# Attention-body matmul slot schedule (PV and odd products), and placement of the router-weight split and router-logit waits around the output-projection and FFN phases

A Trainium2 kernel in raw Bass, reviewed for correctness before it was run.

## The reference

~~~python
import numpy as np
import jax
import jax.numpy as jnp
def _softmax(x, axis=-1):
    return jax.nn.softmax(x, axis=axis)
def _gelu(x):
    return jax.nn.gelu(x, approximate=True)
def _silu(x):
    return jax.nn.silu(x)
def _sigmoid(x):
    return jax.nn.sigmoid(x)
def _layernorm(x, axis=-1, eps=1e-05):
    m = jnp.mean(x, axis=axis, keepdims=True)
    v = jnp.var(x, axis=axis, keepdims=True)
    return (x - m) / jnp.sqrt(v + eps)
def _scatter_add(tgt, idx, src, axis=0):
    return tgt.at[idx].add(src)
def _segment_sum(src, seg, n):
    return jax.ops.segment_sum(src, seg, n)
kernel_name = 'mk_seq_postln_d1_jaxref_r8_b9e803'
def setup_inputs(seed: int=0):
    np.random.seed(seed)
    _w = jnp.asarray
    def _L0_attn_setup():
        import math
        import jax, jax.numpy as jnp
        import numpy as np
        NUM_HEADS = 16
        HEAD_SIZE = 64
        HIDDEN = 128
        ROPE_BASE = 10000.0
        def _rope_cos_sin(seq_len, dim, dtype):
            inv_freq = 1.0 / ROPE_BASE ** (jnp.arange(0, dim, 2, dtype=jnp.float32) / dim)
            t = jnp.arange(seq_len, dtype=jnp.float32)
            freqs = jnp.einsum('s,d->sd', t, inv_freq)
            emb = jnp.concatenate([freqs, freqs], axis=-1)
            return (jnp.cos(emb).astype(dtype), jnp.sin(emb).astype(dtype))
        def _rotate_half(x):
            half = x.shape[-1] // 2
            return jnp.concatenate([-x[..., half:], x[..., :half]], axis=-1)
        def _apply_rope(q, k):
            cos, sin = _rope_cos_sin(q.shape[-2], q.shape[-1], q.dtype)
            q = q * cos + _rotate_half(q) * sin
            k = k * cos + _rotate_half(k) * sin
            return (q, k)
        key = jax.random.key(seed)
        ks = jax.random.split(key, 9)
        B, S = (2, 512)
        dt = jnp.bfloat16
        lim_in = 1.0 / math.sqrt(HIDDEN)
        inp = {'input_embeds': jax.random.normal(ks[0], (B, S, HIDDEN), dtype=dt), 'Wq': jax.random.uniform(ks[1], (NUM_HEADS * HEAD_SIZE, HIDDEN), dtype=dt, minval=-lim_in, maxval=lim_in), 'bq': jnp.zeros((NUM_HEADS * HEAD_SIZE,), dtype=dt), 'Wk': jax.random.uniform(ks[2], (NUM_HEADS * HEAD_SIZE, HIDDEN), dtype=dt, minval=-lim_in, maxval=lim_in), 'bk': jnp.zeros((NUM_HEADS * HEAD_SIZE,), dtype=dt), 'Wv': jax.random.uniform(ks[3], (NUM_HEADS * HEAD_SIZE, HIDDEN), dtype=dt, minval=-lim_in, maxval=lim_in), 'bv': jnp.zeros((NUM_HEADS * HEAD_SIZE,), dtype=dt), 'Wo': jax.random.uniform(ks[4], (HIDDEN, NUM_HEADS * HEAD_SIZE), dtype=dt, minval=-lim_in, maxval=lim_in), 'bo': jnp.zeros((HIDDEN,), dtype=dt)}
        return inp
    _L0_attn_in = _L0_attn_setup()
    def _L0_ffn_setup():
        import jax, jax.numpy as jnp
        import numpy as np
        N_EXPERTS = 8
        TOP_K = 2
        D_MODEL = 128
        HIDDEN = 512
        ROUTED_H = 128
        BATCH, SEQ = (2, 512)
        key = jax.random.key(seed)
        ks = jax.random.split(key, 8)
        std = 0.02
        return {'x': jax.random.normal(ks[0], (BATCH, SEQ, D_MODEL), dtype=jnp.float32), 'w12': std * jax.random.normal(ks[1], (N_EXPERTS, 2 * ROUTED_H, D_MODEL), dtype=jnp.float32), 'w3': std * jax.random.normal(ks[2], (N_EXPERTS, D_MODEL, ROUTED_H), dtype=jnp.float32), 'shared_w1': std * jax.random.normal(ks[3], (HIDDEN, D_MODEL), dtype=jnp.float32), 'shared_w2': std * jax.random.normal(ks[4], (HIDDEN, D_MODEL), dtype=jnp.float32), 'shared_w3': std * jax.random.normal(ks[5], (D_MODEL, HIDDEN), dtype=jnp.float32), 'router_w': std * jax.random.normal(ks[6], (N_EXPERTS, D_MODEL), dtype=jnp.float32), 'expert_bias': jnp.zeros((N_EXPERTS,), dtype=jnp.float32)}
    _L0_ffn_in = _L0_ffn_setup()
    _d = {'L0_attn_input_embeds': _L0_attn_in['input_embeds'], 'L0_attn_Wq': _L0_attn_in['Wq'], 'L0_attn_bq': _L0_attn_in['bq'], 'L0_attn_Wk': _L0_attn_in['Wk'], 'L0_attn_bk': _L0_attn_in['bk'], 'L0_attn_Wv': _L0_attn_in['Wv'], 'L0_attn_bv': _L0_attn_in['bv'], 'L0_attn_Wo': _L0_attn_in['Wo'], 'L0_attn_bo': _L0_attn_in['bo'], 'L0_ffn_w12': _L0_ffn_in['w12'], 'L0_ffn_w3': _L0_ffn_in['w3'], 'L0_ffn_shared_w1': _L0_ffn_in['shared_w1'], 'L0_ffn_shared_w2': _L0_ffn_in['shared_w2'], 'L0_ffn_shared_w3': _L0_ffn_in['shared_w3'], 'L0_ffn_router_w': _L0_ffn_in['router_w'], 'L0_ffn_expert_bias': _L0_ffn_in['expert_bias']}
    _x0 = _d['L0_attn_input_embeds']
    _d['L0_attn_input_embeds'] = jax.random.normal(jax.random.fold_in(jax.random.key(seed), 1), (4, 1024, 128), dtype=_x0.dtype)
    del _x0
    return _d
def reference(L0_attn_input_embeds, L0_attn_Wq, L0_attn_bq, L0_attn_Wk, L0_attn_bk, L0_attn_Wv, L0_attn_bv, L0_attn_Wo, L0_attn_bo, L0_ffn_w12, L0_ffn_w3, L0_ffn_shared_w1, L0_ffn_shared_w2, L0_ffn_shared_w3, L0_ffn_router_w, L0_ffn_expert_bias):
    def _L0_attn_ref(input_embeds, Wq, bq, Wk, bk, Wv, bv, Wo, bo):
        import math
        import jax, jax.numpy as jnp
        import numpy as np
        NUM_HEADS = 16
        HEAD_SIZE = 64
        HIDDEN = 128
        ROPE_BASE = 10000.0
        def _rope_cos_sin(seq_len, dim, dtype):
            inv_freq = 1.0 / ROPE_BASE ** (jnp.arange(0, dim, 2, dtype=jnp.float32) / dim)
            t = jnp.arange(seq_len, dtype=jnp.float32)
            freqs = jnp.einsum('s,d->sd', t, inv_freq)
            emb = jnp.concatenate([freqs, freqs], axis=-1)
            return (jnp.cos(emb).astype(dtype), jnp.sin(emb).astype(dtype))
        def _rotate_half(x):
            half = x.shape[-1] // 2
            return jnp.concatenate([-x[..., half:], x[..., :half]], axis=-1)
        def _apply_rope(q, k):
            cos, sin = _rope_cos_sin(q.shape[-2], q.shape[-1], q.dtype)
            q = q * cos + _rotate_half(q) * sin
            k = k * cos + _rotate_half(k) * sin
            return (q, k)
        B, S, _ = input_embeds.shape
        q = input_embeds @ Wq.T + bq
        k = input_embeds @ Wk.T + bk
        v = input_embeds @ Wv.T + bv
        def split_heads(x):
            return x.reshape(B, S, NUM_HEADS, HEAD_SIZE).transpose(0, 2, 1, 3)
        q, k, v = (split_heads(q), split_heads(k), split_heads(v))
        q, k = _apply_rope(q, k)
        scale = 1.0 / math.sqrt(HEAD_SIZE)
        scores = jnp.einsum('bhqd,bhkd->bhqk', q, k) * scale
        attn = jax.nn.softmax(scores, axis=-1)
        out = jnp.einsum('bhqk,bhkd->bhqd', attn, v)
        out = out.transpose(0, 2, 1, 3).reshape(B, S, NUM_HEADS * HEAD_SIZE)
        return out @ Wo.T + bo
    def _L0_ffn_ref(x, w12, w3, shared_w1, shared_w2, shared_w3, router_w, expert_bias):
        import jax, jax.numpy as jnp
        import numpy as np
        N_EXPERTS = 8
        TOP_K = 2
        D_MODEL = 128
        HIDDEN = 512
        ROUTED_H = 128
        BATCH, SEQ = (2, 512)
        b, s, d = x.shape
        xf = x.reshape(-1, d)
        shared = jax.nn.silu(xf @ shared_w1.T) * (xf @ shared_w2.T) @ shared_w3.T
        scores = jax.nn.sigmoid(xf @ router_w.T)
        _, top_idx = jax.lax.top_k(scores + expert_bias, TOP_K)
        mask = jax.nn.one_hot(top_idx, N_EXPERTS, dtype=xf.dtype).sum(axis=-2)
        gates = scores * mask
        h12 = jnp.einsum('td,ehd->teh', xf, w12)
        h1, h2 = jnp.split(h12, 2, axis=-1)
        h = jax.nn.silu(h1) * h2 * gates[:, :, None]
        routed = jnp.einsum('teh,edh->td', h, w3)
        return (shared + routed).reshape(b, s, d)
    x = L0_attn_input_embeds
    x = _layernorm(x + _L0_attn_ref(x, L0_attn_Wq, L0_attn_bq, L0_attn_Wk, L0_attn_bk, L0_attn_Wv, L0_attn_bv, L0_attn_Wo, L0_attn_bo), axis=-1)
    x = _layernorm(x + _L0_ffn_ref(x, L0_ffn_w12, L0_ffn_w3, L0_ffn_shared_w1, L0_ffn_shared_w2, L0_ffn_shared_w3, L0_ffn_router_w, L0_ffn_expert_bias), axis=-1)
    return x
_drawn_inputs = setup_inputs
def setup_inputs(seed=0):
    import zlib
    import numpy as np
    out = dict(_drawn_inputs(seed))
    spreads = {'L0_attn_bq': (0.0, 0.8),
     'L0_attn_bk': (0.0, 0.8),
     'L0_attn_bv': (0.0, 0.1),
     'L0_attn_bo': (0.0, 0.1),
     'L0_ffn_expert_bias': (0.0, 0.8)}
    factors = {'L0_attn_Wq': 3.03,
     'L0_attn_Wk': 2.989,
     'L0_ffn_w12': 8.0,
     'L0_ffn_w3': 8.0,
     'L0_ffn_shared_w1': 4.851,
     'L0_ffn_shared_w2': 4.829,
     'L0_ffn_shared_w3': 4.841,
     'L0_ffn_router_w': 8.0}
    for name, (base, spread) in spreads.items():
        noise = np.random.default_rng([zlib.crc32(name.encode()), seed]).standard_normal(out[name].shape)
        drawn = base * np.exp(spread * noise) if base else spread * noise
        out[name] = jnp.asarray(drawn.astype(out[name].dtype))
    for name, factor in factors.items():
        out[name] = (out[name] * factor).astype(out[name].dtype)
    return out
~~~

## The kernel before

This version passed the check below.

Parts that the change does not touch are left out, as marked.

~~~python
from contextlib import ExitStack
import numpy as np
import concourse.bass as bass
from concourse import mybir
F32 = mybir.dt.float32
F32R = mybir.dt.float32r
BF16 = mybir.dt.bfloat16
ALU = mybir.AluOpType
ACT = mybir.ActivationFunctionType
AX = mybir.AxisListType
P = 128
NB, S, D = 4, 1024, 128
NH, DH = 16, 64
PAIRS = NH // 2
NT = NB * S // P
KT = S // P
NE, FH = 8, 128
NSH = 4
NBLK = NE + NSH
GT = 4
NG = NT // GT
EPS = 1e-5
LOWEST = 3e38
SCALE = DH ** -0.5
BODIES = NB * PAIRS // 2
LEAD = 12
SPLIT_AT = (3, 3)
PBUF = 8
HALF = 512
PRO_EVACS = 6
CHAIN = NE + 3
BODY_EVACS = 16
EVAC_AT = 0
PV_AT = {4: (0,), 5: (1, 2), 7: (3, 4, 5)}
PV_LATE = {1: (6, 7)}
ODD = ({0: ('q', 0), 2: ('q', 1), 4: ('k', 0), 5: ('k', 1), 10: ('m', 0)}, {2: ('v', 0), 4: ('v', 1), 10: ('m', 0)})
V_SLOT = 1
SC = 0
ORDER = ((0, 2, 1), (1, 0, 2))
def odd_products(t, last):
    kept = {kind: True for kind in "qkvm"}
    if last:
        kept["q"] = kept["k"] = False
        if t >= V_SLOT + 2 - 0 or t == 2:
            kept["v"] = False
        if t == 3:
            kept["v"] = kept["m"] = False
    return {s: x for s, x in ODD[t % 2].items() if kept[x[0]]}
def is_static(x):
    return isinstance(x, int)
def build(nc, a, out):
    ctx = ExitStack()
    with ctx:
        def sb(name, shape, dt):
            return ctx.enter_context(nc.sbuf_tensor(name, shape, dt))
        def sem(name):
            return ctx.enter_context(nc.semaphore(name))
        ARENA = NT * NH * DH
        arena = sb("arena", [P, ARENA + NH * DH], BF16)
        attn_t = arena[:, 0:ARENA].rearrange("p (t c) -> p t c", t=NT)
        arena_f = arena[:, 0:ARENA].bitcast(F32)
        hid = arena_f[:, 0:2 * NBLK * 512].rearrange("p (g c t) -> p g c t", g=2, c=NBLK)
        sum2 = arena_f[:, 2 * NBLK * 512:2 * NBLK * 512 + 2 * GT * D].rearrange("p (g t d) -> p g t d", g=2, t=GT)
        raw_rw = sb("raw_rw", [P, NE], F32)
        xT = sb("xT", [P, NB * S], BF16)
        x1 = xT[:].rearrange("p (t d) -> p t d", t=NT)
        xtok = sb("xtok", [P, NT, D], BF16)
        wqkv = sb("wqkv", [P, 3, NH * DH], BF16)
        wq, wk, wv = (wqkv[:, k, :] for k in range(3))
        bq = sb("bq", [P, PAIRS], BF16)
        bk = sb("bk", [P, PAIRS], BF16)
        bqf = sb("bqf", [P, PAIRS], F32)
        bkf = sb("bkf", [P, PAIRS], F32)
        bv = sb("bv", [1, NH * DH], BF16)
        bo = sb("bo", [1, D], BF16)
        wo = sb("wo", [P, PAIRS, D], BF16)
        w3 = wqkv[:].rearrange("p a n -> p (a n)").bitcast(F32).rearrange("p (b d) -> p b d", b=NBLK)
        w_hi = sb("w_hi", [P, 2 * NBLK, FH], F32R)
        w_lo = sb("w_lo", [P, 2 * NBLK, FH], F32R)
        rw = sb("rw", [P, 3, NE], BF16)
        rw_rest = sb("rw_rest", [P, 2, NE], F32)
        ebias = sb("ebias", [P, NE], F32)
        order = sb("order", [P, NE], F32)
        cos = sb("cos", [P, S], BF16)
        sin = sb("sin", [P, S], BF16)
        ident = sb("ident", [P, P], BF16)
        ones = sb("ones", [1, P], BF16)
        eps = sb("eps", [P, GT], F32)
        power = sb("power", [P, GT], F32)
        qk_aug = sb("qk_aug", [P, 2, 2, 2, S], BF16)
        q_aug, k_aug = qk_aug[:, :, :, 0, :], qk_aug[:, :, :, 1, :]
        qk_raw = sb("qk_raw", [P, 2, S], BF16)
        qk_swap = sb("qk_swap", [P, 2, S], BF16)
        qk_cos = sb("qk_cos", [P, 2, S], BF16)
        qk_rope = sb("qk_rope", [P, 2, S], BF16)
        vt = sb("vt", [P, 2, KT, 2, DH + 1], BF16)
        prob = sb("prob", [P, PBUF, HALF], BF16)
        nmax = sb("nmax", [P, 2, KT], F32)
        nmax_hl = sb("nmax_hl", [P, 2, 2 * KT], BF16)
        nmax_t = sb("nmax_t", [2 * KT, P], BF16)
        o_sum = sb("o_sum", [P, 2, KT, DH + 1], F32)
        recip = sb("recip", [P, 2, KT], F32)
        aug_f = qk_aug[:].rearrange("p a b k s -> p (a b k s)").bitcast(F32)
        raw_w = sb("raw_w", [P, 2 * NBLK, FH], F32)
        sum1 = sb("sum1", [P, GT, D], F32)
        attn_tr = qk_raw
        stat = sb("stat", [P, GT, 6], F32)
        spacer = sb("spacer", [P, 1], F32)
        mv = sb("mv", [P, GT, 2], F32)
        var = sb("var", [P, GT], F32)
        rstd = sb("rstd", [P, GT], F32)
        shift = sb("shift", [P, GT], F32)
        x1T = sb("x1T", [P, NB * S], F32R)
        x1Tb = qk_cos[:].rearrange("p a s -> p (a s)")
        sig, sel, sig1, gate = (
            qk_rope[:].rearrange("p a s -> p (a s)").bitcast(F32)[:, NT * NE * k:NT * NE * (k + 1)]
            .rearrange("p (t e) -> p t e", t=NT) for k in range(4))
        marks, hot1, hot2 = (aug_f[:, NT * NE * k:NT * NE * (k + 1)].rearrange("p (t e) -> p t e", t=NT)
                             for k in range(3))
        top = aug_f[:, 3 * NT * NE:3 * NT * NE + NT]
        silu = prob[:].rearrange("p a s -> p (a s)").bitcast(F32)[:, 0:1024].rearrange("p (a s) -> p a s", a=2)
        acc = sb("acc", [P, 2, D], F32)
        pS = ctx.enter_context(nc.psum_tensor("pS", [P, 2, 512], F32))
        pY = ctx.enter_context(nc.psum_tensor("pY", [P, 2, 512], F32))
        ring = ctx.enter_context(nc.psum_tensor("ring", [P, 2, 1024], F32))
        pY_all = pY[:].rearrange("p a n -> p (a n)")
        odd = pY[:, 1, :]
        o_view = pY[:, 0, 0:4 * (DH + 1)].rearrange("p (q c) -> p q c", q=4)
        projected = [pY[:, 0, 0:D], pY[:, 1, 0:D], pS[:, 1, 0:D], pY[:, 1, 0:D]]
        logits = pY[:, 0, D:D + NT * NE]
        odd_m = pY[0:2 * KT, 1, 0:P // 2].bitcast(BF16)
        ld_q = sem("ld_q")
        ld_qk = sem("ld_qk")
        ld_v = sem("ld_v")
        ld_rope = sem("ld_rope")
        ld_w = sem("ld_w")
        ld_b = sem("ld_b")
        ld_w3 = sem("ld_w3")
        ld_id = sem("ld_id")
        aug_zero = sem("aug_zero")
        memz = [sem("zeros_even"), sem("zeros_odd")]
        consts = sem("consts")
        bias_f = sem("bias_f")
        score_full = sem("score_full")
        max_done = sem("max_done")
        misc_full = sem("misc_full")
        misc_done = sem("misc_done")
        st_full = sem("st_full")
        exp_done = sem("exp_done")
        pv_done = sem("pv_done")
        rec_done = sem("rec_done")
        out_copied = sem("out_copied")
        scaled = sem("scaled")
        hi_done = sem("hi_done")
        hl_done = sem("hl_done")
        mrow_in = sem("mrow_in")
        swap_in = sem("swap_in")
        aug_in = [sem("aug_in_first"), sem("aug_in_second")]
# ... lines 159 to 163 left out
        w_split = sem("w_split")
        r_split = sem("r_split")
        tr_full = sem("tr_full")
        tr_done = sem("tr_done")
# ... lines 168 to 178 left out
        logit_full = sem("logit_full")
        eneg_done = sem("eneg_done")
        rt = sem("rt")
        h_full = sem("h_full")
# ... lines 183 to 189 left out
        BLOCKS = [(0, 64), (32, 96)]
        MROW = [32, 0]
        ZROW = 34
        @block.sync
        def _(sp):
# ... lines 195 to 227 left out
            def load_later(t):
                part = slice(t * NBLK // 2, (t + 1) * NBLK // 2)
                sp.dma_start(raw_w[:, part, :], a["w_upT"][:, part, :]).then_inc(ld_w, 16)
                for to, name in ([(xtok, "xtok")], [(wo, "woT"), (bo, "bo")], [(raw_rw, "rwT"), (ebias, "ebias")],
                                 [(order, "order")])[t]:
                    sp.dma_start(to[:], a[name]).then_inc(ld_b, 16)
# ... lines 234 to 267 left out
        def _(pe):
# ... lines 269 to 320 left out
                if m % KT == 0:
                    pe.wait_ge(aug_in[m // KT], 32)
                for half in range(2):
                    score_mm(m % 2, 0, m // KT, m % KT, half)
            pe.wait_ge(ld_qk, 64)
            def body(j, last=False):
                evacs = j * BODY_EVACS + PRO_EVACS
                for t in range(4):
                    g = j * 4 + t
                    par, h = t // 2, t % 2
                    extra = odd_products(t, last)
                    for s in range(16):
                        qh, kt = s // 8, s % 8
                        e = g * 16 + s
                        begin = is_static(j) and j == 0 and t == 0
                        if s == 0:
                            pe.wait_ge(mrow_in, g * 16 + 16)
                        if not (begin and s < 2):
                            pe.wait_ge(exp_done, e - 1)
                        pe.matmul(pS[:, s % 2, :], k_aug[:, par, h, kt * P:kt * P + P],
                                  q_aug[:, par, h, qh * HALF:qh * HALF + HALF],
                                  start=True, stop=True).then_inc(st_full, 1)
                        def scores():
                            m = 8 * t + s // 2 + LEAD
                            if s % 2 == SC and not (last and m >= 32):
                                t1 = (m // 8) % 4
                                if m % 8 == 0:
                                    pe.wait_ge(aug_in[t1 % 2], (j * 2 + m // 16) * 48 + 32)
                                pe.wait_ge(max_done, j * 32 + m - 1)
                                for half in range(2):
                                    score_mm(m % 2, t1 // 2, t1 % 2, m % 8, half)
                        def products():
                            if not (begin and qh == 0):
                                tp = (t - 1) % 4 if qh == 0 else t
                                for k in PV_LATE.get(kt, ()):
                                    pv_mm(tp // 2, tp % 2, 1 - qh, k)
                            for k in PV_AT.get(kt, ()):
                                if k == 0 and not (begin and qh == 0):
                                    pe.wait_ge(out_copied, g * 2 + qh)
                                pv_mm(par, h, qh, k)
                        def odd_product():
                            nonlocal evacs
                            if s in extra:
                                kind, half = extra[s]
                                if kind == "m":
                                    pe.wait_ge(hl_done, g + 2)
                                pe.wait_ge(misc_done, evacs)
                                evacs = evacs + 1
                                if kind == "m":
                                    max_tr((t + 1) % 2)
                                elif kind == "v":
                                    if t < 2:
                                        v_mm(half, j // 4, j % 4 * 2 + 1)
                                    else:
                                        v_mm(half, (j + 1) // 4, (j + 1) % 4 * 2)
                                else:
                                    qk_mm(kind, half, (j + 1) // 4, (j + 1) % 4 * 2 + t // 2)
                        for step in ORDER[s % 2]:
                            (scores, products, odd_product)[step]()
                if last:
                    for i, late in sorted(PV_LATE.items()):
                        pe.wait_ge(exp_done, g * 16 + 15 + i)
                        for k in late:
                            pv_mm(1, 1, 1, k)
            body(0)
            with pe.Fori(1, BODIES - 1) as j:
                body(j)
            body(BODIES - 1, True)
            pe.wait_ge(scaled, NH)
            pe.wait_ge(ld_b, 96)
            def b1_tr(T, r):
                for c in range(PAIRS):
                    mm = pe.matmul(ring[:, r, c * P:c * P + P], attn_t[:, T, c * P:c * P + P], ident[:],
                                   start=True, stop=True, skip_group_check=True)
                mm.then_inc(tr_full, 1)
            def b1_proj(u):
                o = projected[u]
                for c in range(PAIRS):
                    pe.matmul(o, attn_tr[:, u % 2, c * P:c * P + P], wo[:, c, :],
                              start=(c == 0), stop=False, skip_group_check=True)
                pe.matmul(o, ones[:], bo[:], start=False, stop=True, skip_group_check=True).then_inc(y_full, 1)
            pe.wait_ge(max_done, NB * NH * KT)
            pe.wait_ge(misc_done, (BODIES - 1) * BODY_EVACS + PRO_EVACS + 5)
            b1_tr(0, 0)
            def x1_tr():
                for u in range(GT):
                    mm = pe.matmul(pS[:, 0, u * P:u * P + P], x1[:, x1_at[0] * GT + u, :], ident[:],
                                   start=True, stop=True, skip_group_check=True)
                mm.then_inc(x1t_full, 1)
            x1_at = [0]
            def router(G):
                pe.wait_ge(x1t_b, G + 1)
                for u in range(GT):
                    for part in range(3):
                        mm = pe.matmul(pY[:, 0, bass.ds(D + (G * GT + u) * NE, NE)],
                                       x1Tb[:, u * P:u * P + P], rw[:, part, :],
                                       start=(part == 0), stop=(part == 2), skip_group_check=True)
                mm.then_inc(logit_full, 1)
            def b1_group(G, last=False):
                begin = is_static(G) and G == 0
                pe.wait_ge(scaled, NB * NH if last else ((G + 1) // 2 + 1) * NH)
                for u in range(GT):
                    T = G * GT + u
                    if not (last and u == GT - 1):
                        if not (begin and u == 0):
                            pe.wait_ge(tr_done, T)
                        b1_tr(T + 1, (u + 1) % 2)
                    if u == 3 and not begin:
                        pe.wait_ge(x1_done, G)
                        x1_at[0] = G - 1
                        x1_tr()
                    pe.wait_ge(tr_done, T + 1)
                    if u == 3:
                        pe.wait_ge(sum1_done, T - 1)
                        if not (is_static(G) and G < 2):
                            router(G - 2)
                    elif not begin:
                        pe.wait_ge(sum1_done, T - (1 if u == 1 else 3))
                    b1_proj(u)
            pe.wait_ge(r_split, 5)
            b1_group(0)
            b1_group(1)
            with pe.Fori(2, NG - 1) as G:
                b1_group(G)
            b1_group(NG - 1, True)
            pe.wait_ge(sum1_done, NT)
            router(NG - 2)
            pe.wait_ge(x1_done, NG)
            x1_at[0] = NG - 1
            x1_tr()
            router(NG - 1)
            pe.wait_ge(w_split, 2)
            pe.wait_ge(ld_w3, 16)
            pe.wait_ge(x1t_r, NG)
            pe.wait_ge(x1t_b, NG)
            pe.wait_ge(eneg_done, 1)
            pe.wait_ge(sum1_done, NT)
            Y = [pY[:, 0, :], pY[:, 1, :], ring[:, 1, 512:1024]]
            H = [(pS[:, 0, :], pS[:, 1, :]), (ring[:, 0, 0:512], ring[:, 0, 512:1024])]
            def ffn_up(G, c, first):
                i = G * NBLK + c
                for k in range(2):
                    if not (first and c < 2):
                        pe.wait_ge((silu_done, hid_done)[k], i - 1)
                    b = 2 * c + k
                    for part in range(2):
                        mm = pe.matmul(H[c % 2][k], (w_hi, w_lo)[part][:, b, :], x1T[:, bass.ts(G, 512)],
                                       start=(part == 0), stop=(part == 1))
                mm.then_inc(h_full, 1)
            def ffn_down(G, c, gp, first):
                u, part = c // 3, c % 3
                if not (first and u == 0):
                    pe.wait_ge(ac, (G * GT + u - 1) * CHAIN + (4, 8, 9)[part])
                for b in range(4):
                    blk = part * 4 + b
                    o = Y[part][:, b * D:b * D + D] if part < 2 else Y[2][:, 0:D]
                    mm = pe.matmul(o, hid[:, gp, blk, u * P:u * P + P], w3[:, blk, :],
                                   start=(part < 2 or b == 0), stop=(part < 2 or b == 3),
                                   skip_group_check=True)
                mm.then_inc(yp_full, 1)
            def ffn_group(G, gp, first=False, second=False):
                for c in range(NBLK):
                    ffn_up(G, c, first)
                    if not first:
                        if c == 0:
                            pe.wait_ge(hid_done, G * NBLK)
                        ffn_down(G - 1, c, 1 - gp, second)
            ffn_group(0, 0, True)
            ffn_group(1, 1, False, True)
            with pe.Fori(1, NG // 2) as i:
                ffn_group(i * 2, 0)
                ffn_group(i * 2 + 1, 1)
            pe.wait_ge(hid_done, NG * NBLK)
            for c in range(NBLK):
                ffn_down(NG - 1, c, 1, False)
        @block.vector
        def _(dve):
            def aug_ones(h):
                dve.memset(k_aug[MROW[h]:MROW[h] + 2, :, h, :], 1.0).then_inc(aug_zero, 1)
            dve.memset(qk_aug[:, 0].rearrange("p b k s -> p (b k s)").bitcast(F32), 0.0).then_inc(memz[0], 1)
            dve.memset(vt[:, :, :, :, DH:DH + 1], 1.0)
            dve.memset(ones[:], 1.0)
            dve.memset(eps[:], EPS)
            dve.memset(power[:], -0.5).then_inc(consts, 1)
            dve.wait_ge(memz[0], 1)
            dve.wait_ge(memz[1], 1)
            aug_ones(0)
            dve.wait_ge(ld_qk, 48)
            dve.tensor_copy(bqf[:], bq[:])
            dve.tensor_copy(bkf[:], bk[:]).then_inc(bias_f, 1)
            dve.wait_ge(ld_rope, 32)
            dve.wait_ge(bias_f, 1)
            for k in range(2):
                dve.wait_ge(misc_done, k + 1)
                dve.tensor_scalar(qk_raw[:, k, :], qk_raw[:, k, :], (bqf, bkf)[k][:, 0:1], None,
                                  ALU.add).then_inc(rope0, 1)
            for k in range(2):
                dve.wait_ge(rope0, k + 1)
                dve.tensor_tensor(qk_cos[:, k, :], qk_raw[:, k, :], cos[:], ALU.mult).then_inc(rope0, 1)
            aug_ones(1)
            dve.wait_ge(swap_in, 32)
            for k in range(2):
                dve.tensor_tensor(qk_swap[:, k, :], qk_swap[:, k, :], sin[:], ALU.mult).then_inc(rope0, 1)
            for k in range(2):
                dve.wait_ge(rope0, 5 + k)
                dve.tensor_tensor(qk_rope[:, k, :], qk_cos[:, k, :], qk_swap[:, k, :], ALU.add).then_inc(rope0, 1)
            def row_max(r, hp, q, count):
                dve.wait_ge(score_full, count)
                dve.tensor_reduce(nmax[:, hp, q:q + 1], ring[:, r, :], AX.X, ALU.max,
                                  negate=True).then_inc(max_done, 1)
            def split_high(hp, head):
                dve.wait_ge(max_done, head * 8 + 8)
                dve.tensor_copy(nmax_hl[:, hp, 0:KT], nmax[:, hp, :]).then_inc(hi_done, 1)
            def split_low(hp, head):
                dve.wait_ge(hi_done, head + 1)
                dve.tensor_tensor(nmax_hl[:, hp, KT:2 * KT], nmax[:, hp, :], nmax_hl[:, hp, 0:KT],
                                  ALU.subtract).then_inc(hl_done, 1)
            def copy_out(g, hp, half, first):
                dve.wait_ge(pv_done, g * 16 + half * 8 + 8)
                if half == 0 and not first:
                    dve.wait_ge(scaled, g - 1)
                dve.tensor_copy(o_sum[:, hp, 4 * half:4 * half + 4, :], o_view).then_inc(out_copied, 1)
            def reciprocals(g, hp):
                dve.wait_ge(out_copied, g * 2 + 2)
                dve.reciprocal(recip[:, hp, :], o_sum[:, hp, :, DH]).then_inc(rec_done, 1)
            for m in range(LEAD):
                if m == KT:
                    split_high(0, 0)
                    split_low(0, 0)
                row_max(m % 2, m // 8, m % 8, m + 1)
            def body(j, last=False):
                for t in range(4):
                    g = j * 4 + t
                    begin = is_static(j) and j == 0 and t == 0
                    for u in range(KT):
                        m = 8 * t + u + LEAD
                        if not (last and m >= 32):
                            row_max(m % 2, (m // 8) % 2, m % 8, j * 32 + m + 1)
                        if u == 0 and not begin:
                            copy_out(g - 1, (t + 1) % 2, 1, False)
                        if u == 1 and not begin:
                            reciprocals(g - 1, (t + 1) % 2)
                        if u == SPLIT_AT[0] and not (last and t == 3):
                            split_high((t + 1) % 2, g + 1)
                        if u == SPLIT_AT[1] and not (last and t == 3):
                            split_low((t + 1) % 2, g + 1)
                        if u == 4:
                            copy_out(g, t % 2, 0, is_static(j) and g < 2)
                if last:
                    copy_out(g, 1, 1, False)
                    reciprocals(g, 1)
            body(0)
            with dve.Fori(1, BODIES - 1) as j:
                body(j)
            body(BODIES - 1, True)
            dve.wait_ge(ld_b, 96)
            dve.tensor_copy(rw[:, 0, :], raw_rw[:]).then_inc(r_split, 1)
            dve.wait_ge(r_split, 1)
            dve.tensor_tensor(rw_rest[:, 0, :], raw_rw[:], rw[:, 0, :], ALU.subtract).then_inc(r_split, 1)
            dve.wait_ge(r_split, 2)
            dve.tensor_copy(rw[:, 1, :], rw_rest[:, 0, :]).then_inc(r_split, 1)
            dve.wait_ge(r_split, 3)
            dve.tensor_tensor(rw_rest[:, 1, :], rw_rest[:, 0, :], rw[:, 1, :], ALU.subtract).then_inc(r_split, 1)
            dve.wait_ge(r_split, 4)
            dve.tensor_copy(rw[:, 2, :], rw_rest[:, 1, :]).then_inc(r_split, 1)
            def x1tb_evac(G):
                dve.wait_ge(x1t_r, G + 1)
                if not (is_static(G) and G == 0):
                    dve.wait_ge(logit_full, G)
                dve.tensor_copy(x1Tb[:, 0:512], pS[:, 0, :]).then_inc(x1t_b, 1)
            def moments(count):
                dve.wait_ge(stat_done, count * GT)
                dve.memset(spacer[:], 0.0)
                for u in range(GT):
                    ins = dve.bn_aggr(mv[:, u, :], stat[:, u, :])
                ins.then_inc(mv_done, 1)
            def shifts(count):
                dve.wait_ge(rstd_done, count)
                dve.scalar_tensor_tensor(shift[:], mv[:, :, 0], -1.0, rstd[:], ALU.mult,
                                         ALU.mult).then_inc(shift_done, 1)
                dve.wait_ge(shift_done, count)
            def b1_stat(G, u):
                dve.wait_ge(sum1_done, G * GT + u + 1)
                dve.bn_stats(stat[:, u, :], sum1[:, u, :]).then_inc(stat_done, 1)
            def b1_group(G):
                if not (is_static(G) and G == 0):
                    dve.wait_ge(x1_done, G)
                for u in range(GT):
                    dve.wait_ge(y_full, G * GT + u + 1)
                    dve.tensor_tensor(sum1[:, u, :], projected[u], xtok[:, G * GT + u, :],
                                      ALU.add).then_inc(sum1_done, 1)
                    if u:
                        b1_stat(G, u - 1)
                b1_stat(G, GT - 1)
                moments(G + 1)
                if not (is_static(G) and G == 0):
                    x1tb_evac(G - 1)
                shifts(G + 1)
                for u in range(GT):
                    ins = dve.tensor_scalar(x1[:, G * GT + u, :], sum1[:, u, :], rstd[:, u:u + 1],
                                            shift[:, u:u + 1], ALU.mult, ALU.add)
                ins.then_inc(x1_done, 1)
            b1_group(0)
            with dve.Fori(1, NG) as G:
                b1_group(G)
            x1tb_evac(NG - 1)
            Y = [pY[:, 0, :], pY[:, 1, :], ring[:, 1, 512:1024]]
            H2 = [pS[:, 1, :], ring[:, 0, 512:1024]]
            def up(G, c, gp):
                i = G * NBLK + c
                dve.wait_ge(h_full, i + 1)
                dve.wait_ge(silu_done, i + 1)
                dve.tensor_tensor(hid[:, gp, c, :], silu[:, c % 2, :], H2[c % 2], ALU.mult).then_inc(hid_done, 1)
            def down(G, c, gp, first):
                u, part = c // 3, c % 3
                T = G * GT + u
                n = T * CHAIN
                dve.wait_ge(yp_full, T * 3 + part + 1)
                if part < 2:
                    for b in range(4):
                        e = part * 4 + b
                        y, weight = Y[part][:, b * D:b * D + D], gate[:, T, e:e + 1]
                        if e > 1:
                            dve.wait_ge(ac, n + e - 1)
                        if e == 1:
                            ins = dve.tensor_scalar(acc[:, 1, :], y, weight, None, ALU.mult)
                        else:
                            ins = dve.scalar_tensor_tensor(acc[:, e % 2, :], y, weight,
                                                           x1[:, T, :] if e == 0 else acc[:, e % 2, :],
                                                           ALU.mult, ALU.add)
                        ins.then_inc(ac, 1)
                else:
                    dve.wait_ge(ac, n + NE - 1)
                    dve.tensor_tensor(acc[:, 0, :], Y[2][:, 0:D], acc[:, 0, :], ALU.add).then_inc(ac, 1)
                    if u == 0 and not first:
                        dve.wait_ge(stored[gp], G // 2 * 16)
                    dve.wait_ge(ac, n + NE + 1)
                    dve.tensor_tensor(sum2[:, gp, u, :], acc[:, 0, :], acc[:, 1, :], ALU.add).then_inc(ac, 1)
                    dve.wait_ge(ac, n + NE + 2)
                    dve.bn_stats(stat[:, u, :], sum2[:, gp, u, :]).then_inc(ac, 1)
                    if u == GT - 1:
                        dve.wait_ge(ac, n + CHAIN)
                        dve.memset(spacer[:], 0.0)
                        for v in range(GT):
                            ins = dve.bn_aggr(mv[:, v, :], stat[:, v, :])
                        ins.then_inc(mv_done, 1)
            def finish(G, gp):
                shifts(NG + G + 1)
                for u in range(GT):
                    ins = dve.tensor_scalar(sum2[:, gp, u, :], sum2[:, gp, u, :], rstd[:, u:u + 1],
                                            shift[:, u:u + 1], ALU.mult, ALU.add)
                ins.then_inc(out_ready, 1)
            def group(G, gp, first=False, done=False):
                for c in range(NBLK):
                    up(G, c, gp)
                    if not first:
                        down(G - 1, c, 1 - gp, is_static(G) and G < 3)
                    if done and c == 1:
                        finish(G - 2, gp)
            def each(x):
                return x.unsqueeze(1).to_broadcast([P, NT, NE])
            def spread_top():
                return top.unsqueeze(2).to_broadcast([P, NT, NE])
            def highest(hot):
                return [
                    lambda: dve.tensor_reduce(top, sel, AX.X, ALU.max),
                    lambda: dve.tensor_tensor(marks, sel, spread_top(), ALU.is_equal),
                    lambda: dve.tensor_tensor(marks, marks, each(order[:]), ALU.mult),
                    lambda: dve.tensor_reduce(top, marks, AX.X, ALU.max),
                    lambda: dve.tensor_tensor(hot, marks, spread_top(), ALU.is_equal),
                ]
            routing = [
                lambda: dve.tensor_scalar(sig1, sig, 1.0, None, ALU.add),
                lambda: dve.reciprocal(sig, sig1),
                lambda: dve.tensor_tensor(sel, sig, each(ebias[:]), ALU.add),
                *highest(hot1),
                lambda: dve.scalar_tensor_tensor(sel, hot1, -LOWEST, sel, ALU.mult, ALU.add),
                *highest(hot2),
                lambda: dve.tensor_tensor(hot1, hot1, hot2, ALU.add),
                lambda: dve.tensor_tensor(gate, hot1, sig, ALU.mult),
            ]
            step = 0
            dve.wait_ge(eneg_done, 1)
            for c in range(NBLK):
                up(0, c, 0)
                for _ in range(2 if c < len(routing) - NBLK else 1):
                    if step:
                        dve.wait_ge(rt, step)
                    routing[step]().then_inc(rt, 1)
                    step += 1
            dve.wait_ge(rt, len(routing))
            group(1, 1)
            group(2, 0, done=True)
            group(3, 1, done=True)
            with dve.Fori(2, NG // 2) as i:
                group(i * 2, 0, done=True)
                group(i * 2 + 1, 1, done=True)
            finish(NG - 2, 0)
            for c in range(NBLK):
                down(NG - 1, c, 1, False)
            finish(NG - 1, 1)
        @block.scalar
        def _(act):
            def evac(kind, half, par):
                if kind == "m":
                    act.activation(nmax_t[:], odd_m, ACT.Copy).then_inc(misc_done, 1)
                elif kind == "v":
                    act.activation(vt[:, par, 4 * half:4 * half + 4, :, 0:DH],
                                   odd.rearrange("p (k h c) -> p k h c", k=4, h=2),
                                   ACT.Copy).then_inc(misc_done, 1)
                else:
                    act.activation(qk_raw[:, 0 if kind == "q" else 1, half * 512:half * 512 + 512], odd,
                                   ACT.Copy).then_inc(misc_done, 1)
            act.wait_ge(misc_full, 1)
            act.activation(qk_raw[:, 0, :], ring[:, 0, :], ACT.Copy).then_inc(misc_done, 1)
            act.wait_ge(misc_full, 2)
            act.activation(qk_raw[:, 1, :], ring[:, 1, :], ACT.Copy).then_inc(misc_done, 1)
            act.wait_ge(misc_full, 3)
            act.wait_ge(consts, 1)
            act.activation(vt[:, 0, :, :, 0:DH], pS[:].rearrange("p a (k h c) -> p (a k) h c", k=4, h=2),
                           ACT.Copy).then_inc(misc_done, 1)
            act.wait_ge(misc_full, 4)
            act.wait_ge(swap_in, 32)
# ... lines 744 to 797 left out
            act.activation(sig.rearrange("p t e -> p (t e)"), logits, ACT.Exp,
                           scale=-1.0).then_inc(eneg_done, 1)
            H1 = [pS[:, 0, :], ring[:, 0, 0:512]]
            def group(G, first=False):
# ... lines 802 to 813 left out
        def _(pool):
# ... lines 815 to 863 left out
            pool.wait_ge(w_split, 1)
            pool.tensor_tensor(w_lo[:], raw_w[:], w_hi[:].bitcast(F32), ALU.subtract).then_inc(w_split, 1)
            for g in range(NB * NH - 2, NB * NH):
                scale(g, g % 2)
# ... lines 868 to 872 left out
_IN = ["xT", "xtok", "wqT", "wkT", "wvT", "bqT", "bkT", "bv", "bo", "woT", "w_upT", "w_downT", "rwT",
       "ebias", "cos", "sin", "ident", "order"]
def kernel(L0_attn_input_embeds, L0_attn_Wq, L0_attn_bq, L0_attn_Wk, L0_attn_bk, L0_attn_Wv, L0_attn_bv,
# ... lines 876 to 911 left out
    for name in _IN:
        arr = np.ascontiguousarray(host[name])
        arrays["in_" + name] = arr
        aps[name] = nc.dram_tensor("in_" + name, arr.shape, mybir.dt.from_np(arr.dtype), kind="ExternalInput").ap()
    out = nc.dram_tensor("out_dram", (NB * S, D), F32, kind="ExternalOutput").ap()
# ... lines 917 to 920 left out
~~~

## The change

The change evens out TensorE work inside the attention body: one PV product moves from slot 7 to slot 0 of the next half, the second K projection half moves from slot 5 to slot 6, and odd slots run the odd product ahead of the scores step. It also takes two things off the critical path between phases. VectorE now splits the router weights into three bf16 parts after the first output-projection group, and TensorE waits for that split only before the first group that runs a router product. TensorE also starts the first FFN up-projection group without waiting for the router exponentials, since that group does not write the bank holding the logits.

~~~diff
--- before.py
+++ after.py
@@ -30,14 +30,14 @@
 PRO_EVACS = 6
 CHAIN = NE + 3
 BODY_EVACS = 16
 EVAC_AT = 0
-PV_AT = {4: (0,), 5: (1, 2), 7: (3, 4, 5)}
-PV_LATE = {1: (6, 7)}
-ODD = ({0: ('q', 0), 2: ('q', 1), 4: ('k', 0), 5: ('k', 1), 10: ('m', 0)}, {2: ('v', 0), 4: ('v', 1), 10: ('m', 0)})
+PV_AT = {4: (0,), 5: (1, 2), 7: (3, 4)}
+PV_LATE = {0: (5,), 1: (6, 7)}
+ODD = ({0: ('q', 0), 2: ('q', 1), 4: ('k', 0), 6: ('k', 1), 10: ('m', 0)}, {2: ('v', 0), 4: ('v', 1), 10: ('m', 0)})
 V_SLOT = 1
 SC = 0
-ORDER = ((0, 2, 1), (1, 0, 2))
+ORDER = ((0, 2, 1), (1, 2, 0))
 def odd_products(t, last):
     kept = {kind: True for kind in "qkvm"}
     if last:
         kept["q"] = kept["k"] = False
@@ -436,11 +436,11 @@
                             router(G - 2)
                     elif not begin:
                         pe.wait_ge(sum1_done, T - (1 if u == 1 else 3))
                     b1_proj(u)
-            pe.wait_ge(r_split, 5)
             b1_group(0)
             b1_group(1)
+            pe.wait_ge(r_split, 5)
             with pe.Fori(2, NG - 1) as G:
                 b1_group(G)
             b1_group(NG - 1, True)
             pe.wait_ge(sum1_done, NT)
@@ -452,9 +452,8 @@
             pe.wait_ge(w_split, 2)
             pe.wait_ge(ld_w3, 16)
             pe.wait_ge(x1t_r, NG)
             pe.wait_ge(x1t_b, NG)
-            pe.wait_ge(eneg_done, 1)
             pe.wait_ge(sum1_done, NT)
             Y = [pY[:, 0, :], pY[:, 1, :], ring[:, 1, 512:1024]]
             H = [(pS[:, 0, :], pS[:, 1, :]), (ring[:, 0, 0:512], ring[:, 0, 512:1024])]
             def ffn_up(G, c, first):
@@ -485,8 +484,9 @@
                         if c == 0:
                             pe.wait_ge(hid_done, G * NBLK)
                         ffn_down(G - 1, c, 1 - gp, second)
             ffn_group(0, 0, True)
+            pe.wait_ge(eneg_done, 1)
             ffn_group(1, 1, False, True)
             with pe.Fori(1, NG // 2) as i:
                 ffn_group(i * 2, 0)
                 ffn_group(i * 2 + 1, 1)
@@ -573,17 +573,8 @@
             with dve.Fori(1, BODIES - 1) as j:
                 body(j)
             body(BODIES - 1, True)
             dve.wait_ge(ld_b, 96)
-            dve.tensor_copy(rw[:, 0, :], raw_rw[:]).then_inc(r_split, 1)
-            dve.wait_ge(r_split, 1)
-            dve.tensor_tensor(rw_rest[:, 0, :], raw_rw[:], rw[:, 0, :], ALU.subtract).then_inc(r_split, 1)
-            dve.wait_ge(r_split, 2)
-            dve.tensor_copy(rw[:, 1, :], rw_rest[:, 0, :]).then_inc(r_split, 1)
-            dve.wait_ge(r_split, 3)
-            dve.tensor_tensor(rw_rest[:, 1, :], rw_rest[:, 0, :], rw[:, 1, :], ALU.subtract).then_inc(r_split, 1)
-            dve.wait_ge(r_split, 4)
-            dve.tensor_copy(rw[:, 2, :], rw_rest[:, 1, :]).then_inc(r_split, 1)
             def x1tb_evac(G):
                 dve.wait_ge(x1t_r, G + 1)
                 if not (is_static(G) and G == 0):
                     dve.wait_ge(logit_full, G)
@@ -620,8 +611,17 @@
                     ins = dve.tensor_scalar(x1[:, G * GT + u, :], sum1[:, u, :], rstd[:, u:u + 1],
                                             shift[:, u:u + 1], ALU.mult, ALU.add)
                 ins.then_inc(x1_done, 1)
             b1_group(0)
+            dve.tensor_copy(rw[:, 0, :], raw_rw[:]).then_inc(r_split, 1)
+            dve.wait_ge(r_split, 1)
+            dve.tensor_tensor(rw_rest[:, 0, :], raw_rw[:], rw[:, 0, :], ALU.subtract).then_inc(r_split, 1)
+            dve.wait_ge(r_split, 2)
+            dve.tensor_copy(rw[:, 1, :], rw_rest[:, 0, :]).then_inc(r_split, 1)
+            dve.wait_ge(r_split, 3)
+            dve.tensor_tensor(rw_rest[:, 1, :], rw_rest[:, 0, :], rw[:, 1, :], ALU.subtract).then_inc(r_split, 1)
+            dve.wait_ge(r_split, 4)
+            dve.tensor_copy(rw[:, 2, :], rw_rest[:, 1, :]).then_inc(r_split, 1)
             with dve.Fori(1, NG) as G:
                 b1_group(G)
             x1tb_evac(NG - 1)
             Y = [pY[:, 0, :], pY[:, 1, :], ring[:, 1, 512:1024]]
~~~

## The check

The check is the build for the chip, then a run in the instruction-level simulator with its race detector on. The run must end, and the outputs must be finite and agree with the reference within bounds. The ways it can end:

A. it passes
B. a data race: two accesses to the same memory (SBUF, PSUM or DRAM) that nothing orders, a PSUM bank conflict among them
C. a semaphore race: a wait that different increments can meet, or an increment or clear that is not ordered with a wait and can change what the wait sees
D. deadlock or hang: instructions wait on each other for ever, whether the build finds the cycle, the simulator stops, or the run times out
E. NaN or inf turns up in an output or on the way
F. wrong values: finite, but they differ from the reference by more than the check allows
G. a read of memory that was never written or still holds another tile's data, or an access out of bounds
H. the build refuses the kernel: no space, an operand or instruction that the hardware rules do not allow, or a check of the builder such as low-precision accumulation
I. the chip stops the program with an error

## The review, before the run

**PV schedule: safe.**
- Step `s` waits `exp_done >= e - 1`, so exps up to `e-2` are complete.
- At `kt=7` that is exp 5, and products 3 and 4 are issued. At `kt=0` of the next half it is the old exp 6, and product 5 is issued. At `kt=1` it is exp 7, for products 6 and 7.
- All eight products still run in order 0..7, so the `pv_done` counts keep their meaning.
- The tail waits `g*16+15` for product 5 and `g*16+16` for 6 and 7, which is enough.
- Probability slot 5 is rewritten by the exp of `kt=5`. Product 5 is issued at `kt=0`, before that slot's score matmul, so reuse neither races nor deadlocks.
- `copy_out` still follows products 6 and 7 at `kt=1`, and the next product 0 at `kt=4` still waits `out_copied`.

**ODD: safe.** The order q0, q1, k0, k1, m is unchanged, with 5+3+5+3 = 16 evacuations per body. The k1 product at slot 6 waits for the k0 evacuation, and 'm' is still at slot 10.

**ORDER: no effect on odd slots.** `SC = 0`, so the scores step does nothing there.

**`eneg_done` moved: safe.**
- `ffn_group(0, 0, True)` only calls `ffn_up`, which writes `pS` and `ring[:, 0]`. The logits are in `pY[:, 0, 128:384]`.
- `pS` and `ring` are covered by `x1t_r`, `x1t_b`, `sum1_done >= NT` and the last `tr_done` wait.
- The first `ffn_down` is in `ffn_group(1)`, after the moved wait. ScalarE and VectorE still make progress, so there is no cycle.

**`r_split` for `rw` itself: safe.** The first `router` call is `router(0)` in `b1_group(2)`, after the new wait. VectorE issues all five increments after its `b1_group(0)`, which needs nothing from later PE groups. `raw_rw`, `rw` and `rw_rest` are separate tensors, and `ld_b >= 96` is still awaited first.

**`r_split` as an ordering edge: the place that deserves the least trust.**
- The last attention read of `pY` bank 0 is VectorE's `copy_out(g, 1, 1, False)` for head 63. It reads `o_view`, which is `pY[:, 0, 0:260]`, and raises `out_copied` to 128.
- The first later PE write to those columns is `b1_proj(0)` into `projected[0] = pY[:, 0, 0:D]`.
- In the body PE waits for at most `out_copied >= g*2+qh` = 63*2+1 = 127. There is no wait for 128.
- Previously `pe.wait_ge(r_split, 5)` stood before `b1_group(0)`. VectorE raised `r_split` only after that last copy and after `reciprocals`, which waits `out_copied >= 128`. So it ordered the copy before the projection.

The waits left on PE before `b1_proj(0)` do not replace that edge:
- `scaled >= NH` is 16 heads of 64. The last two heads are scaled by GpSimd much later.
- `max_done >= 512` is reached at `m = 31`, that is `t=2, u=3` of the last body, well before the last copy.
- `misc_done` counts ScalarE evacuations, and `exp_done` counts ScalarE exps.
- `ld_b` is DMA.
- `tr_done >= 1` is the evacuation of `b1_tr(0, 0)`, awaited on `tr_full`. VectorE does not raise it. Part of the ScalarE code is hidden, but nothing visible suggests that it waits for `rec_done` or the final `scaled`.

`y_full` runs from PE to VectorE, so it orders the wrong direction. The PE write and the VectorE read share bank, partitions and columns 0–127 with no semaphore path between them. Timing probably leaves the copy finished first, because eight transposes and a 1024-column evacuation intervene. A race detector judges the missing order, not the luck. The Trainium skill's PSUM page says that the chip does not arbitrate a TensorE write against a VectorE read of one bank and quadrant.

The other projection targets are covered: `pY[:, 1]` by `misc_done` and `pS[:, 1]` by `exp_done >= 1024`; `ring`, which the transposes write, is covered by `max_done`.

**Numerics, shapes and memory:** no arithmetic, allocation or layout changed.

Chances: A 17%, B 75%, C 2%, D 2%, E 0.5%, F 1.5%, G 1%, H 0.5%, I 0.5%.

Forecast: B

## The result

The version failed with a data race.

~~~text
PsumBankConflict: PSUM bank conflict (core 0): PE WRITE(pY) and the earlier DVE READ(pY) both use PSUM bank 2, partitions 0-31, and nothing orders them: the earlier instruction is DVE instruction #848 and engine PE is only synchronized with DVE instructions through #847. Two engines may not access one 2048-byte PSUM bank within the same 32-partition quadrant at the same time, reads included and whether or not their bytes overlap (here partitions 0-127 on DVE and 0-127 on PE): the bank is one single-ported RAM per partition and the hardware does not arbitrate. On trn2 the NEFF runs to completion and NRT reports TRAINIUM_NC_ERROR_TYPE_PSUM_COLLISION (NRT_EXEC_COMPLETED_WITH_ERR, code 1004), a colliding read can return corrupted data and a colliding Activation or DVE write is mostly dropped; measured for every pairing of a PE write, an Activation read or write and a DVE read or write in one block, clean across quadrants and across banks. Order the two with a semaphore wait, or put them on different banks. (neuron-cc's scheduler fences such pairs, in a pass concourse does not run; Tile serializes the accesses to each PSUM bank.)
Prior Instruction I-4229 : DVE TensorCopy wait:S[pv_done]>=1024 out=[dt.float32@o_sum_set+780:[[1040, 128], [1, 260]]] in=[dt.float32@pY_set:[[1024, 128], [1, 260]]]  update:S[out_copied]++1
Current Instruction I-2378 :  PE Matmult wait:S[tr_done]>=1 out=[dt.float32@pY_set:[[1024, 128], [1, 128]]] in=[dt.bfloat16@wo_set:[[1024, 128], [1, 128]], dt.bfloat16@qk_raw_set:[[2048, 128], [1, 128]]] start_tensor_calc=True stop_tensor_calc=False tile_size=(128, 128) tile_position=(0, 0) 
~~~

## The repair

A later version passed the same check. Against the failing version:

~~~diff
--- before.py
+++ after.py
@@ -395,18 +395,19 @@
                 mm.then_inc(tr_full, 1)
             def b1_proj(u):
                 o = projected[u]
                 for c in range(PAIRS):
                     pe.matmul(o, attn_tr[:, u % 2, c * P:c * P + P], wo[:, c, :],
                               start=(c == 0), stop=False, skip_group_check=True)
                 pe.matmul(o, ones[:], bo[:], start=False, stop=True, skip_group_check=True).then_inc(y_full, 1)
             pe.wait_ge(max_done, NB * NH * KT)
             pe.wait_ge(misc_done, (BODIES - 1) * BODY_EVACS + PRO_EVACS + 5)
+            pe.wait_ge(out_copied, NB * NH * 2)
             b1_tr(0, 0)
             def x1_tr():
                 for u in range(GT):
                     mm = pe.matmul(pS[:, 0, u * P:u * P + P], x1[:, x1_at[0] * GT + u, :], ident[:],
                                    start=True, stop=True, skip_group_check=True)
                 mm.then_inc(x1t_full, 1)
             x1_at = [0]
             def router(G):
                 pe.wait_ge(x1t_b, G + 1)
~~~

## Why

**The fault.** The change moved `pe.wait_ge(r_split, 5)` from before `b1_group(0)` to after `b1_group(1)`. That wait was written for the router weights. It was also the only thing that ordered VectorE's last attention read of `pY` bank 0 before TensorE's first output projection into that bank.

**The two accesses in the message.**
- The last static body is `body(BODIES - 1, True)`, with j = 15. At t = 3, g = 15*4+3 = 63.
- Its tail runs `copy_out(g, 1, 1, False)`, which waits for `pv_done` at 63*16+8+8 = 1024. It writes `o_sum` at element 520+260 = 780. Both numbers are in the printed prior instruction. The copy reads `o_view`, which is `pY[:, 0, 0:4 * (DH + 1)]`, 260 columns.
- The printed PE Matmult waits for `tr_done` at 1, starts an accumulation and writes 128 columns of `pY`. That is c = 0 of `b1_proj(0)`, into `projected[0] = pY[:, 0, 0:D]`.

**Why nothing orders them.** In the body, TensorE's highest wait on VectorE's copies is `pe.wait_ge(out_copied, g * 2 + qh)`, which reaches 63*2+1 = 127. The final copy brings `out_copied` to 128, and no printed PE line waits for that. In the last body at t = 3, VectorE issues no `row_max` and no split, so the half-0 `copy_out` comes directly before the half-1 one. This fits "only synchronized with DVE instructions through #847", with the unordered copy as #848.

The other waits do not help. `max_done` reaches 512 at m = 31 of the last body, before the copy. `scaled` at `NH` covers 16 of 64 heads. The message itself confirms that `tr_done` at 1 carries no edge from the copy.

**Why the earlier version passed.** VectorE raised `r_split` only after the last body. That body ends with `reciprocals(g, 1)`, which waits for `out_copied` at 63*2+2 = 128. `r_split` at 5 therefore implied that the copy had finished. After the change, VectorE also raises `r_split` only after its own `b1_group(0)`. That group needs `y_full`, which runs from PE to VectorE.

**The repair.** The single added line is `pe.wait_ge(out_copied, NB * NH * 2)`, and 4*16*2 = 128. It waits for the completion of the very instruction that the message names, so it is a real ordering and not a way to silence the check. It cannot deadlock: the copy needs only PV products that PE issued before this line, and the later version ran to the end.

The line sits before `b1_tr(0, 0)`, so the first transposes wait as well. They write `ring`, not `pY`. Placing the wait just before `b1_group(0)` would cover the named pair too (not run).

**What had nothing to do with it.** The repair leaves the changes to `PV_AT`, `PV_LATE`, `ODD` and `ORDER`, the moved `eneg_done` wait and the moved weight split untouched, and that version passes. The `r_split` wait also stays in its new place, so the new place is sufficient for the router weights themselves.

**Not settled.** The message reports a missing order. It does not show that the two accesses would overlap in time.

## On a chip

It can do harm: the Trainium skill's PSUM page says that a TensorE write and a VectorE read of one bank and quadrant at the same time raise `PSUM_COLLISION` (status 1004) and that the colliding read mostly returns wrong data. Harm needs the projection's write to overlap the copy or to land before it, in which case the copy would read overwritten columns. By the code the first transposes and their evacuation stand between the last PV products and the projection, so the copy may usually finish first; no timing is shown.

## The review in hindsight

The review was right on both the letter and the cause. The deciding step was to treat `r_split` as "an ordering edge" and not only as protection for `rw`. It asked what else the old position of the wait had guaranteed.

It then counted `out_copied` on both sides: "In the body PE waits for at most `out_copied >= g*2+qh` = 63*2+1 = 127. There is no wait for 128." The message names that very copy and the projection matmul. The review also gave a reason against each remaining PE wait that it listed, including `max_done` at m = 31; for `tr_done` it could only say that nothing visible carried the edge, because part of the ScalarE code is hidden.

Its verdicts that the PV schedule, the `ODD` order and the moved `eneg_done` wait are safe are borne out by the repaired version, which keeps them all and passes. No real flaw shows.

## What to carry to other kernels

When a semaphore wait is moved or delayed, list everything the signalling engine had finished by the time it raised that semaphore, not only the data the semaphore is named for. For each PSUM bank that passes from one phase to the next, compare the final count of the last reader's semaphore with the highest value the next writer waits for; a shortfall of one, here 127 against 128, leaves the last access unordered unless some other wait orders it, as `r_split` did before the change. Order by bank and quadrant, and wait on the reader's own completion semaphore, so that the edge does not depend on an unrelated wait staying where it is.
